# A change to a kernel

A Trainium2 kernel in raw Bass. Each change is traced through the code before it is run; then its result is given, and at the end why.

## The inputs

The reference program's inputs, by name, type and shape:

~~~text
x: float32 [8, 256, 256]
ctx_2048: float32 [8, 1601, 256]
mask_BxS2_bk0: bool [8, 1601]
L0_xattn_wq: float32 [256, 2048]
L0_xattn_wk: float32 [256, 512]
L0_xattn_wv: float32 [256, 512]
L0_xattn_wo: float32 [2048, 256]
L0_xattn_wk_ctx: float32 [256, 512]
L0_xattn_wv_ctx: float32 [256, 512]
L0_xattn_q_norm_w: float32 [128]
L0_xattn_k_norm_w: float32 [128]
L0_ffn_gate: float32 [8, 256]
L0_ffn_expert_bias: float32 [8]
L0_ffn_w1: float32 [8, 128, 256]
L0_ffn_w2: float32 [8, 256, 128]
L0_ffn_w3: float32 [8, 128, 256]
L0_ffn_shared_w1: float32 [128, 256]
L0_ffn_shared_w2: float32 [256, 128]
L0_ffn_shared_w3: float32 [128, 256]
L1_ffn_router_w: float32 [256, 8]
L1_ffn_gate_w: float32 [8, 256, 512]
L1_ffn_up_w: float32 [8, 256, 512]
L1_ffn_down_w: float32 [8, 512, 256]
~~~

## The kernel

This version passes the check below. Parts that the changes do not touch are left out, as marked.

~~~python
# ... lines 1 to 3 stand in the diff
F32 = mybir.dt.float32
F32R = mybir.dt.float32r
BF16 = mybir.dt.bfloat16
U32 = mybir.dt.uint32
U8 = mybir.dt.uint8
ALU = mybir.AluOpType
ACT = mybir.ActivationFunctionType
AX = mybir.AxisListType
P = 128
B, L, D = 8, 256, 256
T = 1601
NH, NKV, HD = 16, 4, 128
GRP = NH // NKV
DC = D // P
TOK = B * L
NT = TOK // P
QT = L // P
CT = -(-T // P)
TP = CT * P
KB = QT + CT
NK = KB * P
NKV_USED = QT * P + T
BG = B * NKV
NEG = -1.0e30
ROW = 1.0 / HD
E0, H0 = 8, 128
# ... lines 30 to 32 left out
def scope(ctx, nc):
    sems = []
    def sb(name, shape, dt=F32):
        return ctx.enter_context(nc.sbuf_tensor(name, shape, dt))
    def psum(name, shape, dt=F32):
        return ctx.enter_context(nc.psum_tensor(name, shape, dt))
    def sem(name):
        sems.append(ctx.enter_context(nc.semaphore(name)))
        return sems[-1]
    def clear(error, *_):
# ... lines 43 to 45 left out
        with nc.Block() as block:
            @block.gpsimd
            def _(pool):
                first = 0
# ... lines 50 to 57 left out
NORM_TILES = 4
NORM_PARTS = NT // NORM_TILES
# ... lines 60 to 64 left out
    tiles = range(part * NORM_TILES, (part + 1) * NORM_TILES)
# ... lines 66 to 70 left out
def norm_rstd(nc, pool, mean_var, rstd, half, memory, part):
    _, var_eps, _, var_ready, eps_added, rstd_ready = memory
    tiles = slice(part * NORM_TILES, (part + 1) * NORM_TILES)
    pool.wait_ge(var_ready, (part + 1) * NORM_TILES)
    nc.gpsimd.tensor_scalar(var_eps[:, tiles], mean_var[:, tiles, 1], LN_EPS, 1.0, ALU.add, ALU.mult).then_inc(eps_added, 1)
    pool.wait_ge(eps_added, part + 1)
    nc.gpsimd.tensor_tensor(rstd[:, tiles], var_eps[:, tiles], half[:, 0:NORM_TILES], ALU.pow).then_inc(rstd_ready, 1)
# ... lines 78 to 81 left out
X_TILES = NT // X_PARTS
# ... lines 83 to 85 left out
    sb, _, sem = scope(ctx, nc)
# ... lines 87 to 95 left out
        sb, psum, sem = scope(ctx, nc)
        stats = sb("stats1", [P, NT, 6])
        var_eps = sb("var_eps1", [P, NT])
        w_raw = sb("w1_raw", [P, DC, W1])
# ... lines 100 to 105 left out
        xn = sb("xn1", [P, 2, D])
        xt_hi = sb("xt1_hi", [P, 2, DC, P], F32R)
        xt_lo = sb("xt1_lo", [P, 2, DC, P], F32R)
# ... lines 109 to 129 left out
        stats_ready, var_ready, eps_added, rstd_ready = sem("stats1s"), sem("var1s"), sem("eps1s"), sem("rstd1s")
        w_hi_done, w_lo_done, w2_hi_done = sem("w1_hi_done"), [sem(f"w1_lo_done{j}") for j in range(WPIECES)], sem("w2_hi_done")
        table_ready = sem("table_ready")
        xn_ready, xt_ready = sem("xn1_ready"), sem("xt1_ready")
        xt_hi_done, xt_lo_done = sem("xt1_hi_done"), sem("xt1_lo_done")
# ... lines 135 to 204 left out
                def high(t):
                    act.wait_ge(xt_ready, t + 1)
                    if t >= 2:
                        act.wait_ge(proj_done, (t - 1) * GRAN)
                        act.wait_ge(v_done, t - 1)
                    nc.scalar.activation(xt_hi[:, t % 2, :, :], ps_x[:, 0:D].rearrange("p (c n) -> p c n", c=DC),
                                         ACT.Copy).then_inc(xt_hi_done, 1)
# ... lines 212 to 267 left out
                def normalise(t):
                    dve.wait_ge(rstd_ready, t + 1)
                    if t >= 2:
                        dve.wait_ge(xt_ready, t - 1)
                    nc.vector.tensor_scalar(xn[:, t % 2, :], x_sb[:, t, :], mean_var[:, t, 0:1], rstd[:, t:t + 1],
                                            ALU.subtract, ALU.mult).then_inc(xn_ready, 1)
                def low(t):
                    dve.wait_ge(xt_hi_done, t + 1)
                    if t >= 2:
                        dve.wait_ge(proj_done, (t - 1) * GRAN)
                        dve.wait_ge(v_done, t - 1)
                    nc.vector.tensor_tensor(xt_lo[:, t % 2, :, :], ps_x[:, 0:D].rearrange("p (c n) -> p c n", c=DC),
                                            xt_hi[:, t % 2, :, :].bitcast(F32), ALU.subtract).then_inc(xt_lo_done, 1)
# ... lines 281 to 402 left out
                def transpose_x(t):
                    pe.wait_ge(xn_ready, t + 1)
                    if t:
                        pe.wait_ge(xt_lo_done, t)
                    for c in range(DC):
                        last = nc.tensor.transpose(ps_x[:, c * P:c * P + P], xn[:, t % 2, c * P:c * P + P], ident[:, :])
                    last.then_inc(xt_ready, 1)
# ... lines 410 to 462 left out
    _, _, _, kq_loaded, v_loaded, wo_hi, wo_lo, first, (kq_hi, kq_lo, vv_hi, vv_lo) = operands[:9]
# ... lines 464 to 468 left out
        sb, psum, sem = scope(ctx, nc)
# ... lines 470 to 490 left out
        t_done, k_copied, v_copied, store_begun = sem("t2_done"), sem("k2_copied"), sem("v2_copied"), sem("store2_begun")
# ... lines 492 to 547 left out
                def high(i, p):
                    j, before = pair_place(i, p)
                    act.wait_ge(c_loaded[j], 16 * (before + 1))
                    if positive((i * 2 + p - 1) * 2):
                        act.wait_ge(v_done, (i * 2 + p - 1) * 2)
                    nc.scalar.activation(c_hi[:, j, :, :, :], c_raw[:, j, :, :].rearrange("p t (c n) -> p t c n", c=DC), ACT.Copy).then_inc(c_hi_done, 1)
# ... lines 554 to 612 left out
                def low(i, p):
                    j, _ = pair_place(i, p)
                    dve.wait_ge(c_hi_done, i * 2 + p + 1)
                    if positive((i * 2 + p - 1) * 2):
                        dve.wait_ge(v_done, (i * 2 + p - 1) * 2)
                    nc.vector.tensor_tensor(c_lo[:, j, :, :, :], c_raw[:, j, :, :].rearrange("p t (c n) -> p t c n", c=DC),
                                            c_hi[:, j, :, :, :].bitcast(F32), ALU.subtract).then_inc(c_lo_done, 1)
# ... lines 620 to 625 left out
                def normalise(i, t):
                    dve.wait_ge(rms_done, i * TB + t + 1)
                    if positive(i * TB + t - TB + 1):
                        dve.wait_ge(t_done, i * TB + t - TB + 1)
                    nc.vector.tensor_tensor(normed[:, t % TB, :].rearrange("p (h d) -> p h d", h=NKV),
                                            ps_k[:, t % TB, :].rearrange("p (h d) -> p h d", h=NKV),
                                            rms[:, t % TB, :].unsqueeze(2).to_broadcast([P, NKV, HD]), ALU.mult).then_inc(normed_done, 1)
# ... lines 633 to 755 left out
PC = 512
PB = 4
# ... lines 758 to 761 left out
OPERANDS = (("q", [P, GRP, L]), ("k", [P, NK]), ("v", [P, KB * HD]))
# ... lines 763 to 767 left out
    sb, _, sem = scope(ctx, nc)
    first = [sb(f"{name}_{part}0", shape, F32R) for name, shape in OPERANDS for part in ("hi", "lo")]
# ... lines 770 to 779 left out
    cols = slice(x * PC, min((x + 1) * PC, KB * HD))
# ... lines 781 to 796 left out
def attention(nc, q_dram, k_dram, v_dram, r_dram, x_sb, ident, ident_bf, mask_bf, ctx_operands, operands):
    _, _, _, kq_loaded, v_loaded, wo_hi, wo_lo, first, (kq_hi, kq_lo, vv_hi, vv_lo), _, q_scaled = operands
    with ExitStack() as ctx:
        sb, psum, sem = scope(ctx, nc)
        second = [sb(f"{name}_{part}1", shape, F32R) for name, shape in OPERANDS for part in ("hi", "lo")]
        q_hi, q_lo, k_hi, k_lo, v_hi, v_lo = zip(first, second)
        w2_hi, w2_lo, _, c_hi, c_lo = ctx_operands[:5]
        prob = [ctx_operands[-1]] + [sb(f"prob{n}", [P, NK]) for n in range(1, PB)]
# ... lines 805 to 811 left out
        ps_s = psum("ps_s", [P, 4, PC])
        ps_t = psum("ps_t", [P, 2, PC])
        ps_o = psum("ps_o", [P, 2, PC])
        scores_ready = sem("scores_ready")
        max_ready = sem("max_ready")
        neg_max_ready = sem("neg_max_ready")
        exp_done = sem("exp_done")
# ... lines 819 to 833 left out
        with nc.Block() as block:
# ... lines 835 to 1066 left out
            def _(pe):
# ... lines 1068 to 1114 left out
                def project(i, u):
# ... lines 1116 to 1118 left out
                    for h in range(GRP):
                        hh = bass.ds((i % 2) * (BODY_IT * GRP) + gi * GRP + h, 1)
                        a_hi, a_lo = o_hi[:, (u // 2) % 2, h, :], o_lo[:, (u // 2) % 2, h, :]
# ... lines 1122 to 1158 left out
NG = NT // GT
EXP_FLOOR = -44.0
# ... lines 1161 to 1173 stand in the diff
        bias = sb("bias4", [P, E0])
        xn = sb("xn4", [P, NT, D])
        xt = sb("xt4", [P, DC, TOK])
        score = sb("score4", [P, NT, E0])
        biased = sb("biased4", [P, NT, E0])
# ... lines 1179 to 1181 left out
        first = sb("first4", [P, NT, E0])
# ... lines 1183 to 1197 left out
        act_bf = sb("act4_bf", [P, 2, N], BF16)
        y_bf = sb("y4_bf", [P, 2, 2 * D], BF16)
# ... lines 1200 to 1211 stand in the diff
        xn_ready, xt_ready, xt_copied = sem("xn4s"), sem("xt4s"), sem("xt4_copied")
        logits, score_exps, score_dens, scored, added = sem("logits4"), sem("score_exp4s"), sem("score_den4s"), sem("scored4"), sem("biased4s")
# ... lines 1214 to 1219 left out
        h1_copied, h3_copied, exp_ready, den_ready, log_ready, inv_ready = sem("h1_4_copied"), sem("h3_4_copied"), sem("exp4s"), sem("den4s"), sem("log_den4s"), sem("inv4s")
# ... lines 1221 to 1224 left out
        with nc.Block() as block:
            @block.sync
            def _(sp):
# ... lines 1228 to 1232 left out
                for e in range(E0):
# ... lines 1234 to 1236 left out
                    sp.dma_start(w_raw[:, 2, e, :], w2_dram[e]).then_inc(w_loaded[e], 16)
                def turn(k):
# ... lines 1239 to 1241 left out
                    sp.sem_inc(turn_begun, 1)
# ... lines 1243 to 1248 stand in the diff
            def _(pool):
                for part in range(NORM_PARTS):
                    norm_rstd(nc, pool, mean_var, rstd, half, norm, part)
                for e in range(E0):
# ... lines 1253 to 1255 left out
                def scale(k):
# ... lines 1257 to 1260 left out
                    for t in range(GT):
                        tile = i * GT + t
                        nc.gpsimd.tensor_scalar(xb[:, k % XB_RING, t * D:(t + 1) * D], xn[:, tile, :], weight[:, tile, e:e + 1], 1.0,
                                                ALU.mult, ALU.mult).then_inc(xb_ready, 1)
                pool.wait_ge(xn_ready, NT)
                pool.wait_ge(weighted, 1)
                for k in range(STEPS0):
                    scale(k)
# ... lines 1269 to 1274 stand in the diff
                    act.wait_ge(xt_ready, g + 1)
                    nc.scalar.activation(xt[:, :, g * 2 * P:(g + 1) * 2 * P].rearrange("p c (t n) -> p c t n", t=2),
                                         turned[g % 4].rearrange("p (t c n) -> p c t n", t=2, c=DC), ACT.Copy).then_inc(xt_copied, 1)
# ... lines 1278 to 1284 left out
                def copy_y(k):
                    act.wait_ge(y_done, 2 * k + 1)
                    if k:
                        act.wait_ge(summed, 2 * (k - 1) + 1)
                    nc.scalar.activation(y_bf[:, 0, :], ps_y[:, 0, :], ACT.Copy).then_inc(y_copied[0], 1)
# ... lines 1290 to 1317 left out
                for k in range(STEPS0):
                    inverse(k)
                    if k + 2 < STEPS0:
                        exponential(k + 2)
                    if k >= 2:
# ... lines 1323 to 1328 stand in the diff
            def _(dve):
                def choose():
                    dve.wait_ge(score_exps, 1)
                    nc.vector.tensor_scalar(score_den[:, :, :], score_exp[:, :, :], 1.0, None, ALU.add).then_inc(score_dens, 1)
# ... lines 1333 to 1384 left out
                def copy_y(k):
                    dve.wait_ge(y_done, 2 * k + 2)
                    if k:
                        dve.wait_ge(summed, 2 * k)
                    nc.vector.tensor_copy(y_bf[:, 1, :], ps_y[:, 1, :]).then_inc(y_copied[1], 1)
# ... lines 1390 to 1412 left out
                for k in range(STEPS0):
# ... lines 1414 to 1417 left out
                    if k + 1 < STEPS0:
                        denominator(k + 1)
                    if k % E0 == 3 and k > E0:
                        dve.wait_ge(x_added, 2 * (k // E0))
# ... lines 1422 to 1431 stand in the diff
                def turn(g):
                    pe.wait_ge(xn_ready, 2 * g + 2)
# ... lines 1434 to 1496 left out
                def sums(k):
                    for h in range(2):
                        pe.wait_ge(y_copied[h], k + 1)
                        for t in range(2):
                            last = add(2 * h + t, ident_bf[:, :], y_bf[:, h, t * D:t * D + D], last=k % E0 == E0 - 1)
                        last.then_inc(summed, 1)
# ... lines 1503 to 1516 left out
                for k in range(STEPS0):
                    if k + 4 < STEPS0:
                        hidden_1(k + 4)
                    if k + 3 < STEPS0:
# ... lines 1521 to 1523 left out
                    if k % E0 == 2 and k > E0:
# ... lines 1525 to 1556 stand in the diff
        neg_max = sb("neg_max5", [P, 4])
        piece_sum = sb("piece_sum5", [P, 2, SL])
# ... lines 1559 to 1575 stand in the diff
            return not (last and n >= UB)
        def wait_low(engine, b, x):
            if b < 2:
# ... lines 1579 to 1642 stand in the diff
                    nc.gpsimd.tensor_tensor(r_lo[:, b % 2, lo:hi, :], raw_r[:, lo:hi, :], r_hi[:, b % 2, lo:hi, :].bitcast(F32),
                                            ALU.subtract).then_inc(rl_done, 1)
                def normalise(i, v):
                    tile = i * UB + v
                    pool.wait_ge(xt_ready, tile - 1)
                    nc.gpsimd.tensor_scalar(xn[:, v % 2, :], x_sb[:, tile, :], mean_var[:, tile, 0:1], rstd_scaled[:, tile:tile + 1],
# ... lines 1649 to 1659 stand in the diff
                            if not (last and u >= 2):
                                split_r(i, u // 2 + 1, x)
# ... lines 1662 to 1664 left out
                body(LAST, True)
# ... lines 1666 to 1684 stand in the diff
                            act.wait_ge(sum_ready, i * UB + n - 1)
                    nc.scalar.activation(prob[:, n % 2, lo:hi], prob[:, n % 2, lo:hi], ACT.Exp, bias=neg_max[:, n % 4:n % 4 + 1],
                                         accum_out=piece_sum[:, n % 2, p:p + 1]).then_inc(exp_done, 1)
                def high(i, u, c):
# ... lines 1689 to 1694 left out
                def high_x(i, v):
                    act.wait_ge(xt_ready, i * UB + v + 1)
                    if positive((i * UB + v - 1) * SL):
                        act.wait_ge(scores_ready, (i * UB + v - 1) * SL)
                    nc.scalar.activation(xt_hi[:, v % 2, :, :], ps_o[:, v % 2, D:2 * D].rearrange("p (c n) -> p c n", c=DC), ACT.Copy).then_inc(xt_hi_done, 1)
                def store_rows(i, u):
                    at = i * UB + u
# ... lines 1702 to 1723 stand in the diff
                            if exists(u + (s + 1) // SL, last):
                                high(i, u + (s + 1) // SL, (s + 1) % SL)
                            if exists(u + 1, last):
                                exp(i, u + 1, s)
# ... lines 1728 to 1745 left out
            def _(dve):
                def normalise(i, v):
                    tile = bass.ds(i * UB + v, 1)
                    if positive(i * UB + v - 1):
                        dve.wait_ge(xt_ready, i * UB + v - 1)
                    nc.vector.tensor_scalar(xn[:, v % 2, :], x_sb[:, tile, :].rearrange("p a n -> p (a n)"),
                                            mean_var[:, tile, 0], rstd_scaled[:, tile], ALU.subtract, ALU.mult).then_inc(xn_ready, 1)
                def low_x(i, v):
                    dve.wait_ge(xt_hi_done, i * UB + v + 1)
                    if positive((i * UB + v - 1) * SL):
                        dve.wait_ge(scores_ready, (i * UB + v - 1) * SL)
                    nc.vector.tensor_tensor(xt_lo[:, v % 2, :, :], ps_o[:, v % 2, D:2 * D].rearrange("p (c n) -> p c n", c=DC),
                                            xt_hi[:, v % 2, :, :].bitcast(F32), ALU.subtract).then_inc(xt_lo_done, 1)
                def penalty(i, b):
# ... lines 1760 to 1768 stand in the diff
                        dve.wait_ge(pt_ready, (i * UB + n - 2) * SL + p + 1)
                    dve.wait_ge(scores_ready, (i * UB + n) * SL + p + 1)
                    nc.vector.tensor_tensor_reduce(prob[:, n % 2, lo:hi], ps_s[:, p, 0:hi - lo], pen[:, (n // 2) % 2, lo:hi], 1.0, 4.0 * NEG,
                                                   ALU.add, ALU.max, piece_max[:, n % 2, p:p + 1]).then_inc(max_ready, 1)
                def negative_maximum(i, n):
                    dve.wait_ge(max_ready, (i * UB + n + 1) * SL)
# ... lines 1775 to 1785 left out
                def low(i, u, c):
# ... lines 1787 to 1791 left out
                    nc.vector.tensor_tensor(pt_lo[:, k % RINGC, 0:w], ps_t[:, k % 2, 0:w], pt_hi[:, k % RINGC, 0:w].bitcast(F32),
                                            ALU.subtract).then_inc(lo_done, 1)
                def add_x(i, u):
                    tile = bass.ds(i * UB + u, 1)
                    dve.wait_ge(inv_ready, i * UB + u + 1)
# ... lines 1797 to 1840 stand in the diff
                            if s < SL - 1 and exists(u + (s + 2) // SL, last):
                                low(i, u + (s + 2) // SL, (s + 2) % SL)
                            if exists(u + 2, last):
                                piece_maximum(i, u + 2, s)
                            if s == 0:
                                inverse_sum(i, u)
                            if s == 1:
                                if positive(i * UB + u):
                                    add_x(i, u - 1) if u else add_x(i - 1, UB - 1)
                                if u % 2 == 0 and not last:
                                    penalty(i, u // 2 + 2)
                            if s == 2 and exists(u + 3, last):
# ... lines 1853 to 1858 stand in the diff
                for i in range(1, LAST):
# ... lines 1860 to 1863 left out
            def _(pe):
                def transpose_x(i, v):
# ... lines 1866 to 1871 left out
                    if positive(i * UB + v - 1):
                        pe.wait_ge(xt_lo_done, i * UB + v - 1)
                    for c in range(DC):
# ... lines 1875 to 1897 stand in the diff
                    if positive(i * UB * SL + k - 1):
                        pe.wait_ge(lo_done, i * UB * SL + k - 1)
                    for n, blk in enumerate(blocks(c)):
                        last = nc.tensor.transpose(ps_t[:, k % 2, n * P:n * P + P], prob[:, u % 2, blk * P:blk * P + P], ident[:, :])
                    last.then_inc(pt_ready, 1)
                def products(i, u, c):
# ... lines 1904 to 1913 left out
                    out = ps_o[:, u % 2, 0:D]
                    for n, blk in enumerate(blocks(c)):
                        p_hi, p_lo = pt_hi[:, k % RINGC, n * P:n * P + P], pt_lo[:, k % RINGC, n * P:n * P + P]
                        nc.tensor.matmul(out, p_hi, r_hi[:, b, blk, :], start=blk == 0, stop=False)
# ... lines 1918 to 1926 stand in the diff
                transpose_x(0, 2)
# ... lines 1928 to 1945 left out
def route_to_slots(nc, x_sb, router_dram, weights_dram, weights, w_loaded, mean_var, rstd, half, ident, upper_bf, ones_bf, iota,
                   read_at, write_at, fact, expert_of):
    with ExitStack() as ctx:
        sb, psum, sem = scope(ctx, nc)
        norm = norm_memory(sb, sem, "norm4")
        router = sb("router6", [P, DC, E1])
        xn = sb("xn6", [P, NT, D])
# ... lines 1953 to 1964 left out
        end = sb("end6", [P, E1])
# ... lines 1966 to 1989 left out
        xn_ready, xt_ready, xt_copied, logits, scored = sem("xn6s"), sem("xt6s"), sem("xt6_copied"), sem("logits6"), sem("scored6")
# ... lines 1991 to 2148 left out
        sb, psum, sem = scope(ctx, nc)
        xg = sb("xg7", [P, RING, D])
        xn = sb("xn7", [P, 2, D])
# ... lines 2152 to 2164 left out
        xn_ready, xt_ready, xt_copied, gate_done, up_done = sem("xn7s"), sem("xt7s"), sem("xt7_copied"), sem("gate7"), sem("up7")
# ... lines 2166 to 2257 left out
                def normalise(s):
                    dve.wait_ge(gathered[s % RING], 16 * (s // RING + 1))
                    if s >= 2:
                        dve.wait_ge(xt_ready, s - 1)
                    nc.vector.tensor_scalar(xn[:, s % 2, :], xg[:, s % RING, :], fact[:, 1, s:s + 1], fact[:, 2, s:s + 1],
                                            ALU.subtract, ALU.mult).then_inc(xn_ready, 1)
# ... lines 2264 to 2288 left out
def program(nc, x_dram, ctx_dram, ctx_t_dram, mask_dram, wq, wk, wv, wo, wk_ctx, wv_ctx, q_norm_w, k_norm_w,
# ... lines 2290 to 2295 left out
    x_rows = nc.dram_tensor("x_rows_scratch", (TOK, D), F32).ap()
    with ExitStack() as ctx:
        sb, _, sem = scope(ctx, nc)
        x_sb = sb("x_sb", [P, NT, D])
        ident = sb("ident", [P, P])
        ident_bf = sb("ident_bf", [P, P], BF16)
        iota = sb("iota", [P, P])
# ... lines 2303 to 2305 left out
        half = sb("half", [P, 64])
        mean_var = sb("mean_var", [P, NT, 2])
        rstd = sb("rstd", [P, NT])
# ... lines 2309 to 2312 left out
        with ExitStack() as context_ctx:
            ctx_operands = context_operands(context_ctx, nc)
            self_projections(nc, x_sb, x_dram.rearrange("b (t p) d -> p (b t) d", p=P), ((iota, iota_dram), (upper, upper_dram), (causal, causal_dram)), consts_loaded,
                             (wq, wk, wv), rope_dram, q_norm_w, k_norm_w, q_dram, k_dram, v_dram, ctx_t_dram, (wk_ctx, wv_ctx), ctx_operands,
                             mean_var, rstd, half, half_made, ident, ident_dram, sq_sum)
            with ExitStack() as attention_ctx:
                operands = attention_operands(attention_ctx, nc)
                context_projections(nc, ctx_t_dram, k_norm_w, wo, q_dram, k_dram, v_dram, r_dram, half, ident,
                                    ((ident_bf, ident), (upper_bf, upper), (causal_bf, causal)), (consts_loaded, 48), ones_bf,
# ... lines 2322 to 2330 stand in the diff
        read_at = sb("read_at", [P, ESLOTS], U32)
# ... lines 2332 to 2360 left out
        ("ident", np.eye(P, dtype=np.float32)), ("iota", np.tile(np.arange(P, dtype=np.float32), (P, 1))),
# ... lines 2362 to 2372 left out
~~~

## The check

Each version is built for the chip and then run in the instruction-level simulator with its race detector on. The run must end, and the outputs must be finite and agree with the reference within bounds. A version can fail by a data race, a semaphore race, a deadlock, NaN or inf, wrong values, a read of memory that it has not written, or a refusal by the build. The simulator fills memory that was never written with NaN and refuses most reads of bytes that still belong to an earlier tile.

## Change 1, to the kernel above

~~~diff
--- before.py
+++ after.py
@@ -1,3 +1,4 @@
+from collections import namedtuple
 from contextlib import ExitStack
 import concourse.bass as bass
 from concourse import mybir
@@ -1161,13 +1162,62 @@
 SHARED = NG
 STEPS0 = NG * E0
 XB_RING, XBT_RING = 4, 4
-def moe_two_of_eight(nc, x_sb, norm_next, gate_dram, bias_dram, w1_dram, w3_dram, w2_dram, sw1_dram, sw3_dram, sw2_dram,
+MEM_KEYS = CT * P
+MEM_PIECES = [(0, 3), (3, 6), (6, 9), (9, CT)]
+MemoryOperands = namedtuple("MemoryOperands", [
+    "area", "keys", "mask", "pen", "rstd_scaled", "xn", "xt_hi", "xt_lo", "ps_s", "t_loaded", "r_loaded", "m_loaded", "th_done", "tl_first",
+    "pen_ready", "scaled", "xn_ready", "xt_ready", "xt_hi_done", "xt_lo_done", "scores_ready"])
+def memory_operands(ctx, nc):
+    sb, psum, sem = scope(ctx, nc)
+    return MemoryOperands(
+        area=sb("area5", [P, 2 * CT * D]), keys=sb("keys5_even", [P, 2, DC, MEM_KEYS], F32R), mask=sb("mask5", [P, 2, T], U8), pen=sb("pen5", [P, 2, T], BF16),
+        rstd_scaled=sb("rstd5", [P, NT]), xn=sb("xn5", [P, 2, D]), xt_hi=sb("xt5_hi", [P, 2, DC, P], F32R), xt_lo=sb("xt5_lo", [P, 2, DC, P], F32R),
+        ps_s=psum("ps_s5", [P, len(MEM_PIECES), 512]), t_loaded=[sem(f"t5_loaded{x}") for x in range(4)], r_loaded=[sem(f"r5_loaded{x}") for x in range(4)],
+        m_loaded=[sem(f"m5_loaded{j}") for j in range(2)], th_done=sem("t5_hi"), tl_first=sem("t5_lo_first"), pen_ready=sem("pen5s"), scaled=sem("rstd5s"),
+        xn_ready=sem("xn5s"), xt_ready=sem("xt5s"), xt_hi_done=sem("xt5_his"), xt_lo_done=sem("xt5_los"), scores_ready=sem("scores5"))
+def raw_keys(m):
+    return m.area[:, 0:CT * D].rearrange("p (t n) -> p t n", t=CT)
+def raw_rows(m):
+    return m.area[:, CT * D:2 * CT * D].rearrange("p (t n) -> p t n", t=CT)
+def piece_cols(p):
+    return MEM_PIECES[p][0] * P, min(MEM_PIECES[p][1] * P, T)
+def keys_of_piece(w, b, x):
+    return w[b % 2][:, :, MEM_PIECES[x][0] * P:MEM_PIECES[x][1] * P].rearrange("p c (t n) -> p t c n", n=P)
+def raw_of_piece(m, x):
+    return raw_keys(m)[:, MEM_PIECES[x][0]:MEM_PIECES[x][1], :].rearrange("p t (c n) -> p t c n", c=DC)
+def load_mask(sp, mask_dram, m, b, j):
+    sp.dma_start(m.mask[:, j, :], mask_dram[bass.ds(b, 1), :].to_broadcast([P, T])).then_inc(m.m_loaded[j], 16)
+def load_keys(sp, ctx_t_dram, m, b, x):
+    lo, hi = MEM_PIECES[x]
+    sp.dma_start(raw_keys(m)[:, lo:hi, :], ctx_t_dram[bass.ds(b * CT + lo, hi - lo)].rearrange("t p c n -> p t (c n)")).then_inc(m.t_loaded[x], 16)
+def load_rows(sp, ctx_dram, m, b, x):
+    lo, hi = MEM_PIECES[x]
+    sp.dma_start(raw_rows(m)[:, lo:hi, :], ctx_dram[bass.ds(b, 1), lo * P:hi * P, :].rearrange("a (t p) d -> p (a t) d", p=P)).then_inc(m.r_loaded[x], 16)
+def scale_rstd(nc, dve, rstd, rstd_ready, m, first, end):
+    dve.wait_ge(rstd_ready, end)
+    tiles = slice(first * NORM_TILES, end * NORM_TILES)
+    nc.vector.tensor_scalar(m.rstd_scaled[:, tiles], rstd[:, tiles], float(D) ** -0.5, None, ALU.mult).then_inc(m.scaled, 1)
+def make_penalty(nc, m, b):
+    nc.vector.tensor_scalar(m.pen[:, b % 2, :], m.mask[:, b % 2, :], -NEG, NEG, ALU.mult, ALU.add).then_inc(m.pen_ready, 1)
+def score_piece(nc, m, t_hi, t_lo, n, b, p):
+    lo, hi = piece_cols(p)
+    hi += (hi - lo) % 2
+    out = m.ps_s[:, p, 0:hi - lo]
+    for c in range(DC):
+        a_hi, a_lo = m.xt_hi[:, n % 2, c, :], m.xt_lo[:, n % 2, c, :]
+        k_hi, k_lo = t_hi[b % 2][:, c, lo:hi], t_lo[b % 2][:, c, lo:hi]
+        nc.tensor.matmul(out, a_hi, k_hi, start=c == 0, stop=False)
+        nc.tensor.matmul(out, a_hi, k_lo, start=False, stop=False)
+        last = nc.tensor.matmul(out, a_lo, k_hi, start=False, stop=c == DC - 1)
+    last.then_inc(m.scores_ready, 1)
+AHEAD = 3
+def moe_two_of_eight(nc, memory, ctx_t_dram, ctx_dram, mask_dram, x_sb, norm_next, gate_dram, bias_dram, w1_dram, w3_dram, w2_dram, sw1_dram, sw3_dram, sw2_dram,
                      mean_var, rstd, half, ident, ident_bf, iota):
     with ExitStack() as ctx:
         sb, psum, sem = scope(ctx, nc)
         N = GT * P
         norm = norm_memory(sb, sem, "norm2")
-        w_raw = sb("w4_raw", [P, 3, E0, D])
+        w_raw = memory.area[:, 0:3 * E0 * D].rearrange("p (n e d) -> p n e d", n=3, e=E0)
         w_bf = sb("w4_bf", [P, 3, E0, D], BF16)
         sw = sb("w4_shared", [P, 3, D])
         gate = sb("gate4", [P, DC, E0])
@@ -1200,12 +1250,12 @@
         score_exp = sb("score_exp4", [P, NT, E0])
         score_den = sb("score_den4", [P, NT, E0])
         ps_acc = psum("ps_acc4", [P, 2, 512])
-        ps_h1 = psum("ps_h1_4", [P, 2, 512])
-        ps_h3 = psum("ps_h3_4", [P, 2, 512])
+        ps_h1, ps_h3 = memory.ps_s[:, 0:2, :], memory.ps_s[:, 2:4, :]
         ps_y = psum("ps_y4", [P, 2, 512])
         pair_h1, pair_h3 = (ps_h1[:, 0, :], ps_h1[:, 1, :]), (ps_h3[:, 0, :], ps_h3[:, 1, :])
         turned = [ps_h1[:, 0, :], ps_h3[:, 0, :], ps_h3[:, 1, :], ps_y[:, 1, :]]
         ps_logits = ps_y[:, 0, 0:NT * E0]
+        first_x = [ps_h1[:, 0, v * D:(v + 1) * D].rearrange("p (c n) -> p c n", c=DC) for v in range(2)]
         w_loaded = [sem(f"w4_loaded{e}") for e in range(E0)]
         sw_loaded, gate_loaded = sem("sw4_loaded"), sem("gate4_loaded")
         w_cast = sem("w4_cast")
@@ -1243,6 +1293,20 @@
                     sp.dma_start(xbt[:, k % XBT_RING, :, :], xb[:, k % XB_RING, :], transpose=True).then_inc(xbt_loaded[k % XBT_RING], 16)
                 for k in range(STEPS0):
                     turn(k)
+                    if k == 8:
+                        sp.wait_ge(w_cast, 3 * E0)
+                    if k >= 8 and k % 2 == 0:
+                        x = k // 2 - 4
+                        if x < 4:
+                            load_keys(sp, ctx_t_dram, memory, 0, x)
+                        elif x < 6:
+                            load_mask(sp, mask_dram, memory, x - 4, x - 4)
+                        elif x < 10:
+                            load_rows(sp, ctx_dram, memory, 0, x - 6)
+                for x in range(4):
+                    sp.wait_ge(memory.th_done, x + 1)
+                    sp.wait_ge(memory.tl_first, x + 1)
+                    load_keys(sp, ctx_t_dram, memory, 1, x)
                 for j in range(XBT_RING):
                     sp.wait_ge(xbt_loaded[j], 16 * (STEPS0 // XBT_RING))
             @block.gpsimd
@@ -1269,6 +1333,13 @@
                     if k % E0 == 0 and k > E0:
                         norm_rstd(nc, pool, mean_var, rstd, half, norm_next, k // E0 - 2)
                 norm_rstd(nc, pool, mean_var, rstd, half, norm_next, NG - 2)
+                keys_hi, keys_lo = [memory.keys[:, 0]], [memory.keys[:, 1]]
+                for x in range(4):
+                    pool.wait_ge(memory.t_loaded[x], 16)
+                    nc.gpsimd.tensor_copy(keys_of_piece(keys_hi, 0, x), raw_of_piece(memory, x)).then_inc(memory.th_done, 1)
+                    pool.wait_ge(memory.th_done, x + 1)
+                    nc.gpsimd.tensor_tensor(keys_of_piece(keys_lo, 0, x), raw_of_piece(memory, x),
+                                            keys_of_piece(keys_hi, 0, x).bitcast(F32), ALU.subtract).then_inc(memory.tl_first, 1)
             @block.scalar
             def _(act):
                 for g in range(PAIRS):
@@ -1323,6 +1394,10 @@
                         copy_y(k - 2)
                     if k + 2 < STEPS0:
                         copy_h3(k + 2)
+                    if k == STEPS0 - 2:
+                        act.wait_ge(memory.xt_ready, 2)
+                        for v in range(2):
+                            nc.scalar.activation(memory.xt_hi[:, v, :, :], first_x[v], ACT.Copy).then_inc(memory.xt_hi_done, 1)
                 for k in (STEPS0 - 2, STEPS0 - 1):
                     copy_y(k)
             @block.vector
@@ -1422,10 +1497,24 @@
                         norm_mean_var(nc, dve, x_sb, mean_var, norm_next, k // E0 - 1)
                     if k >= 2:
                         copy_y(k - 2)
+                    if k == STEPS0 - 5:
+                        scale_rstd(nc, dve, rstd, norm_next[-1], memory, 0, 2)
+                    if k == STEPS0 - 4:
+                        dve.wait_ge(memory.scaled, 1)
+                        for v in range(2):
+                            nc.vector.tensor_scalar(memory.xn[:, v, :], x_sb[:, v, :], mean_var[:, v, 0:1], memory.rstd_scaled[:, v:v + 1],
+                                                    ALU.subtract, ALU.mult).then_inc(memory.xn_ready, 1)
+                    if k == STEPS0 - 1:
+                        dve.wait_ge(memory.xt_hi_done, 2)
+                        for v in range(2):
+                            nc.vector.tensor_tensor(memory.xt_lo[:, v, :, :], first_x[v], memory.xt_hi[:, v, :, :].bitcast(F32),
+                                                    ALU.subtract).then_inc(memory.xt_lo_done, 1)
                     silu(k)
                     gated(k)
-                for k in (STEPS0 - 2, STEPS0 - 1):
-                    copy_y(k)
+                copy_y(STEPS0 - 2)
+                dve.wait_ge(memory.m_loaded[0], 16)
+                make_penalty(nc, memory, 0)
+                copy_y(STEPS0 - 1)
                 add_x(NG - 1)
             @block.tensor
             def _(pe):
@@ -1525,32 +1614,39 @@
                         shared_outputs(k // E0)
                     if k >= 2:
                         sums(k - 2)
+                    if k == STEPS0 - 3:
+                        pe.wait_ge(memory.xn_ready, 2)
+                        pe.wait_ge(h1_copied, STEPS0 - 1)
+                        for v in range(2):
+                            for c in range(DC):
+                                last = nc.tensor.transpose(first_x[v][:, c, :], memory.xn[:, v, c * P:c * P + P], ident[:, :])
+                            last.then_inc(memory.xt_ready, 1)
+                def first_scores(p):
+                    pe.wait_ge(memory.xt_lo_done, 2)
+                    pe.wait_ge(memory.tl_first, p + 1)
+                    score_piece(nc, memory, [memory.keys[:, 0]], [memory.keys[:, 1]], 0, 0, p)
                 outputs(STEPS0 - 1)
-                for k in (STEPS0 - 2, STEPS0 - 1):
-                    sums(k)
-def memory_attention(nc, x_sb, norm, ctx_t_dram, ctx_dram, mask_dram, x_rows, rows_written, mean_var, rstd, half, ident):
+                sums(STEPS0 - 2)
+                first_scores(0)
+                sums(STEPS0 - 1)
+                pe.wait_ge(h1_copied, STEPS0)
+                pe.wait_ge(h3_copied, STEPS0)
+                for p in range(1, AHEAD):
+                    first_scores(p)
+def memory_attention(nc, memory, x_sb, norm, ctx_t_dram, ctx_dram, mask_dram, x_rows, rows_written, mean_var, rstd, half, ident):
     UB = 2 * QT
     NB = NT // UB
     LAST = NB - 1
-    KP = CT * P
-    SL = 4
+    SL = len(MEM_PIECES)
     RINGC = 4
-    PIECES = [(0, 3), (3, 6), (6, 9), (9, CT)]
     with ExitStack() as ctx:
         sb, psum, sem = scope(ctx, nc)
-        raw_t = sb("raw_t5", [P, CT, DC * P])
-        raw_r = sb("raw_r5", [P, CT, D])
-        mask = sb("mask5", [P, 2, T], U8)
-        pen = sb("pen5", [P, 2, T], BF16)
-        t_hi = sb("t_hi5", [P, 2, DC, KP], F32R)
-        t_lo = sb("t_lo5", [P, 2, DC, KP], F32R)
+        raw_r, pen, rstd_scaled, xn, xt_hi, xt_lo, ps_s = raw_rows(memory), memory.pen, memory.rstd_scaled, memory.xn, memory.xt_hi, memory.xt_lo, memory.ps_s
+        keys_odd = sb("keys5_odd", [P, 2, DC, MEM_KEYS], F32R)
+        t_hi, t_lo = [memory.keys[:, 0], keys_odd[:, 0]], [memory.keys[:, 1], keys_odd[:, 1]]
         r_hi = sb("r_hi5", [P, 2, CT, D], F32R)
         r_lo = sb("r_lo5", [P, 2, CT, D], F32R)
-        rstd_scaled = sb("rstd5", [P, NT])
-        xn = sb("xn5", [P, 2, D])
-        xt_hi = sb("xt5_hi", [P, 2, DC, P], F32R)
-        xt_lo = sb("xt5_lo", [P, 2, DC, P], F32R)
-        prob = sb("prob5", [P, 2, KP])
+        prob = sb("prob5", [P, 2, MEM_KEYS])
         pt_hi = sb("pt5_hi", [P, RINGC, 512], F32R)
         pt_lo = sb("pt5_lo", [P, RINGC, 512], F32R)
         piece_max = sb("piece_max5", [P, 2, SL])
@@ -1559,17 +1655,15 @@
         row_sum = sb("row_sum5", [P, 2])
         inv_row = sb("inv_row5", [P, 2])
         inv_sum = sb("inv_sum5", [P, 2])
-        ps_s = psum("ps_s5", [P, SL, 512])
         ps_t = psum("ps_t5", [P, 2, 512])
         ps_o = psum("ps_o5", [P, 2, 512])
         EARLY = NORM_PARTS - 1
-        t_loaded, r_loaded, m_loaded = [sem(f"t5_loaded{x}") for x in range(4)], [sem(f"r5_loaded{x}") for x in range(4)], [sem(f"m5_loaded{j}") for j in range(2)]
-        th_done, tl_done, rh_done, rl_done = sem("t5_hi"), sem("t5_lo"), sem("r5_hi"), sem("r5_lo")
-        tl_first, xn_pool = sem("t5_lo_first"), sem("xn5_pool")
-        mask_begun, store_begun = sem("mask5_begun"), sem("store5_begun")
-        zeroed, pen_ready, scaled = sem("zeroed5"), sem("pen5s"), sem("rstd5s")
-        xn_ready, xt_ready, xt_hi_done, xt_lo_done = sem("xn5s"), sem("xt5s"), sem("xt5_his"), sem("xt5_los")
-        scores_ready, max_ready, neg_max_ready, exp_done = sem("scores5"), sem("max5"), sem("neg_max5s"), sem("exp5")
+        t_loaded, r_loaded, m_loaded, th_done, tl_first = memory.t_loaded, memory.r_loaded, memory.m_loaded, memory.th_done, memory.tl_first
+        pen_ready, scaled, xn_ready, xt_ready, xt_hi_done, xt_lo_done = memory.pen_ready, memory.scaled, memory.xn_ready, memory.xt_ready, memory.xt_hi_done, memory.xt_lo_done
+        scores_ready = memory.scores_ready
+        tl_done, rh_done, rl_done, xn_pool = sem("t5_lo"), sem("r5_hi"), sem("r5_lo"), sem("xn5_pool")
+        mask_begun, store_begun, zeroed = sem("mask5_begun"), sem("store5_begun"), sem("zeroed5")
+        max_ready, neg_max_ready, exp_done = sem("max5"), sem("neg_max5s"), sem("exp5")
         sum_ready, recip_ready, inv_ready = sem("sum5"), sem("recip5"), sem("inv5")
         pt_ready, hi_done, lo_done, pv_done, x_added = sem("pt5"), sem("pt5_his"), sem("pt5_los"), sem("pv5"), sem("x5_added")
         def exists(n, last):
@@ -1579,64 +1673,40 @@
                 engine.wait_ge(tl_first, b * 4 + x + 1)
             else:
                 engine.wait_ge(tl_done, (b - 2) * 4 + x + 1)
-        def cols(p):
-            return PIECES[p][0] * P, min(PIECES[p][1] * P, T)
         def blocks(c):
-            return range(*PIECES[c])
-        def keys_of_piece(w, b, x):
-            return w[:, b % 2, :, PIECES[x][0] * P:PIECES[x][1] * P].rearrange("p c (t n) -> p t c n", n=P)
+            return range(*MEM_PIECES[c])
         with nc.Block() as block:
             @block.sync
             def _(sp):
-                def load_mask(b, j):
-                    sp.dma_start(mask[:, j, :], mask_dram[bass.ds(b, 1), :].to_broadcast([P, T])).then_inc(m_loaded[j], 16)
-                def load_t(b, x):
-                    lo, hi = PIECES[x]
-                    sp.dma_start(raw_t[:, lo:hi, :], ctx_t_dram[bass.ds(b * CT + lo, hi - lo)].rearrange("t p c n -> p t (c n)")).then_inc(t_loaded[x], 16)
-                def load_r(b, x):
-                    lo, hi = PIECES[x]
-                    sp.dma_start(raw_r[:, lo:hi, :], ctx_dram[bass.ds(b, 1), lo * P:hi * P, :].rearrange("a (t p) d -> p (a t) d", p=P)).then_inc(r_loaded[x], 16)
-                for x in range(4):
-                    load_t(0, x)
-                for j in range(2):
-                    load_mask(j, j)
-                for x in range(4):
-                    load_r(0, x)
-                for x in range(4):
-                    sp.wait_ge(th_done, x + 1)
-                    wait_low(sp, 0, x)
-                    load_t(1, x)
                 def both(i, more):
                     for j in range(2):
                         for x in range(4):
                             if more:
                                 sp.wait_ge(th_done, (i * 2 + j + 1) * 4 + x + 1)
                                 wait_low(sp, i * 2 + j + 1, x)
-                                load_t(i * 2 + j + 2, x)
+                                load_keys(sp, ctx_t_dram, memory, i * 2 + j + 2, x)
                             if more or j == 0:
                                 sp.wait_ge(rh_done, (i * 2 + j) * 4 + x + 1)
                                 sp.wait_ge(rl_done, (i * 2 + j) * 4 + x + 1)
-                                load_r(i * 2 + j + 1, x)
+                                load_rows(sp, ctx_dram, memory, i * 2 + j + 1, x)
                         if more:
                             sp.wait_ge(pen_ready, i * 2 + j + 1)
                             sp.sem_inc(mask_begun, 1)
-                            load_mask(i * 2 + j + 2, j)
+                            load_mask(sp, mask_dram, memory, i * 2 + j + 2, j)
                 for i in range(LAST):
                     both(i, True)
                 both(LAST, False)
             @block.gpsimd
             def _(pool):
-                nc.gpsimd.memset(prob[:, :, T:KP], 0.0).then_inc(zeroed, 1)
-                norm_rstd(nc, pool, mean_var, rstd, half, norm, EARLY)
+                nc.gpsimd.memset(prob[:, :, T:MEM_KEYS], 0.0).then_inc(zeroed, 1)
                 def split_t(i, b, x):
-                    lo, hi = PIECES[x]
                     pool.wait_ge(th_done, (i * 2 + b) * 4 + x + 1)
                     if positive((i * 2 + b - 2) * 2 * SL + 2 * SL):
                         pool.wait_ge(scores_ready, (i * 2 + b - 1) * 2 * SL)
-                    nc.gpsimd.tensor_tensor(keys_of_piece(t_lo, b, x), raw_t[:, lo:hi, :].rearrange("p t (c n) -> p t c n", c=DC),
+                    nc.gpsimd.tensor_tensor(keys_of_piece(t_lo, b, x), raw_of_piece(memory, x),
                                             keys_of_piece(t_hi, b, x).bitcast(F32), ALU.subtract).then_inc(tl_done, 1)
                 def split_r(i, b, x):
-                    lo, hi = PIECES[x]
+                    lo, hi = MEM_PIECES[x]
                     pool.wait_ge(rh_done, (i * 2 + b) * 4 + x + 1)
                     if positive((i * 2 + b - 1) * 2 * SL):
                         pool.wait_ge(pv_done, (i * 2 + b - 1) * 2 * SL)
@@ -1649,11 +1719,14 @@
                                             ALU.subtract, ALU.mult).then_inc(xn_pool, 1)
                 for x in range(4):
                     split_r(0, 0, x)
-                pool.wait_ge(scaled, 2)
                 def body(i, last):
+                    if i == 1:
+                        pool.wait_ge(scaled, 2)
                     for u in range(UB):
                         if exists(u + 4, last):
                             normalise(i, u + 4)
+                        if i == 0 and u == 2:
+                            norm_rstd(nc, pool, mean_var, rstd, half, norm, EARLY)
                         for x in (2 * (u % 2), 2 * (u % 2) + 1):
                             if not last:
                                 split_t(i, u // 2 + 2, x)
@@ -1666,19 +1739,19 @@
             @block.scalar
             def _(act):
                 def split_t(i, b, x):
-                    lo, hi = PIECES[x]
+                    lo, hi = MEM_PIECES[x]
                     act.wait_ge(t_loaded[x], (i * 2 + b + 1) * 16)
                     if positive((i * 2 + b - 1) * 2 * SL):
                         act.wait_ge(scores_ready, (i * 2 + b - 1) * 2 * SL)
-                    nc.scalar.activation(keys_of_piece(t_hi, b, x), raw_t[:, lo:hi, :].rearrange("p t (c n) -> p t c n", c=DC), ACT.Copy).then_inc(th_done, 1)
+                    nc.scalar.activation(keys_of_piece(t_hi, b, x), raw_of_piece(memory, x), ACT.Copy).then_inc(th_done, 1)
                 def split_r(i, b, x):
-                    lo, hi = PIECES[x]
+                    lo, hi = MEM_PIECES[x]
                     act.wait_ge(r_loaded[x], (i * 2 + b + 1) * 16)
                     if positive((i * 2 + b - 1) * 2 * SL):
                         act.wait_ge(pv_done, (i * 2 + b - 1) * 2 * SL)
                     nc.scalar.activation(r_hi[:, b % 2, lo:hi, :], raw_r[:, lo:hi, :], ACT.Copy).then_inc(rh_done, 1)
                 def exp(i, n, p):
-                    lo, hi = cols(p)
+                    lo, hi = piece_cols(p)
                     if p == 0:
                         act.wait_ge(neg_max_ready, i * UB + n + 1)
                         if positive(i * UB + n - 1):
@@ -1702,22 +1775,21 @@
                     act.wait_ge(x_added, at + 1)
                     act.sem_inc(store_begun, 1)
                     act.dma_start(x_rows[bass.ds(at * P, P), :], x_sb[:, bass.ds(at, 1), :].rearrange("p a n -> p (a n)")).then_inc(rows_written, 16)
-                split_t(0, 0, 0)
-                high_x(0, 0)
-                split_t(0, 0, 1)
-                high_x(0, 1)
-                split_t(0, 0, 2)
-                split_t(0, 0, 3)
-                for x in range(4):
-                    split_r(0, 0, x)
+                split_r(0, 0, 0)
                 split_t(0, 1, 0)
+                split_t(0, 1, 1)
+                split_r(0, 0, 1)
                 act.wait_ge(zeroed, 1)
-                for p in range(SL):
-                    exp(0, 0, p)
-                    if p + 1 < SL:
-                        split_t(0, 1, p + 1)
+                exp(0, 0, 0)
+                exp(0, 0, 1)
+                split_t(0, 1, 2)
+                high(0, 0, 0)
+                exp(0, 0, 2)
                 high_x(0, 2)
-                high(0, 0, 0)
+                split_r(0, 0, 2)
+                exp(0, 0, 3)
+                split_t(0, 1, 3)
+                split_r(0, 0, 3)
                 def body(i, last):
                     for u in range(UB):
                         for s in range(SL):
@@ -1760,9 +1832,9 @@
                     dve.wait_ge(m_loaded[b % 2], 16 * (i + b // 2 + 1))
                     if positive((i * 2 + b - 1) * 2 * SL):
                         dve.wait_ge(max_ready, (i * 2 + b - 1) * 2 * SL)
-                    nc.vector.tensor_scalar(pen[:, b % 2, :], mask[:, b % 2, :], -NEG, NEG, ALU.mult, ALU.add).then_inc(pen_ready, 1)
+                    make_penalty(nc, memory, b)
                 def piece_maximum(i, n, p):
-                    lo, hi = cols(p)
+                    lo, hi = piece_cols(p)
                     if p == 0 and n % 2 == 0:
                         dve.wait_ge(pen_ready, i * 2 + n // 2 + 1)
                     if positive((i * UB + n - 2) * SL + p + 1):
@@ -1797,44 +1869,28 @@
                     dve.wait_ge(pv_done, (i * UB + u + 1) * SL)
                     x_t = x_sb[:, tile, :].rearrange("p a n -> p (a n)")
                     nc.vector.scalar_tensor_tensor(x_t, ps_o[:, u % 2, 0:D], inv_sum[:, u % 2:u % 2 + 1], x_t, ALU.mult, ALU.add).then_inc(x_added, 1)
-                def scale_rstd(first, end):
-                    dve.wait_ge(norm[-1], end)
-                    tiles = slice(first * NORM_TILES, end * NORM_TILES)
-                    nc.vector.tensor_scalar(rstd_scaled[:, tiles], rstd[:, tiles], float(D) ** -0.5, None, ALU.mult).then_inc(scaled, 1)
-                scale_rstd(0, EARLY)
-                dve.wait_ge(scaled, 1)
-                normalise(0, 0)
-                normalise(0, 1)
-                norm_mean_var(nc, dve, x_sb, mean_var, norm, EARLY)
                 def low_t(b, x):
-                    lo, hi = PIECES[x]
                     dve.wait_ge(th_done, b * 4 + x + 1)
-                    nc.vector.tensor_tensor(keys_of_piece(t_lo, b, x), raw_t[:, lo:hi, :].rearrange("p t (c n) -> p t c n", c=DC),
+                    nc.vector.tensor_tensor(keys_of_piece(t_lo, b, x), raw_of_piece(memory, x),
                                             keys_of_piece(t_hi, b, x).bitcast(F32), ALU.subtract).then_inc(tl_first, 1)
-                low_t(0, 0)
-                low_x(0, 0)
-                low_t(0, 1)
-                low_x(0, 1)
-                penalty(0, 0)
-                low_t(0, 2)
-                piece_maximum(0, 0, 0)
-                low_t(0, 3)
-                for p in range(1, SL):
+                for p in range(SL):
                     piece_maximum(0, 0, p)
                 negative_maximum(0, 0)
-                scale_rstd(EARLY, NORM_PARTS)
                 normalise(0, 2)
-                for p in range(SL):
-                    piece_maximum(0, 1, p)
+                low_t(1, 0)
+                piece_maximum(0, 1, 0)
+                piece_maximum(0, 1, 1)
+                low_t(1, 1)
+                low(0, 0, 0)
+                piece_maximum(0, 1, 2)
+                low_x(0, 2)
+                piece_maximum(0, 1, 3)
                 negative_maximum(0, 1)
-                low_t(1, 0)
+                low(0, 0, 1)
+                low_t(1, 2)
                 penalty(0, 1)
-                low_x(0, 2)
                 normalise(0, 3)
-                for x in range(1, SL):
-                    low_t(1, x)
-                low(0, 0, 0)
-                low(0, 0, 1)
+                low_t(1, 3)
                 def body(i, last):
                     for u in range(UB):
                         for s in range(SL):
@@ -1853,6 +1909,10 @@
                                 low_x(i, u + 3)
                         if exists(u + 2, last):
                             negative_maximum(i, u + 2)
+                        if i == 0 and u == 1:
+                            norm_mean_var(nc, dve, x_sb, mean_var, norm, EARLY)
+                        if i == 0 and u == 3:
+                            scale_rstd(nc, dve, rstd, norm[-1], memory, 2, NORM_PARTS)
                         if exists(u + 1, last):
                             low(i, u + 1, 1)
                 body(0, False)
@@ -1875,23 +1935,14 @@
                         last = nc.tensor.transpose(ps_o[:, v % 2, D + c * P:D + c * P + P], xn[:, v % 2, c * P:c * P + P], ident[:, :])
                     last.then_inc(xt_ready, 1)
                 def scores(i, n, p):
-                    b = (n // 2) % 2
-                    lo, hi = cols(p)
-                    hi += (hi - lo) % 2
+                    b = n // 2
                     if p == 0:
                         pe.wait_ge(xt_lo_done, i * UB + n + 1)
                     if n % 2 == 0:
                         wait_low(pe, i * 2 + n // 2, p)
                     if positive((i * UB + n - 1) * SL + p + 1):
                         pe.wait_ge(max_ready, (i * UB + n - 1) * SL + p + 1)
-                    out = ps_s[:, p, 0:hi - lo]
-                    for c in range(DC):
-                        a_hi, a_lo = xt_hi[:, n % 2, c, :], xt_lo[:, n % 2, c, :]
-                        k_hi, k_lo = t_hi[:, b, c, lo:hi], t_lo[:, b, c, lo:hi]
-                        nc.tensor.matmul(out, a_hi, k_hi, start=c == 0, stop=False)
-                        nc.tensor.matmul(out, a_hi, k_lo, start=False, stop=False)
-                        last = nc.tensor.matmul(out, a_lo, k_hi, start=False, stop=c == DC - 1)
-                    last.then_inc(scores_ready, 1)
+                    score_piece(nc, memory, t_hi, t_lo, n, b, p)
                 def transposes(i, u, c):
                     k = u * SL + c
                     pe.wait_ge(exp_done, (i * UB + u) * SL + c + 1)
@@ -1918,9 +1969,7 @@
                         nc.tensor.matmul(out, p_hi, r_lo[:, b, blk, :], start=False, stop=False)
                         last = nc.tensor.matmul(out, p_lo, r_hi[:, b, blk, :], start=False, stop=blk == CT - 1)
                     last.then_inc(pv_done, 1)
-                for v in range(2):
-                    transpose_x(0, v)
-                for p in range(SL):
+                for p in range(AHEAD, SL):
                     scores(0, 0, p)
                 for p in range(SL):
                     scores(0, 1, p)
@@ -2322,9 +2371,12 @@
                                     sq_sum, ctx_operands, operands)
                 attention(nc, q_dram, k_dram, v_dram, r_dram, x_sb, ident, ident_bf, causal_bf, ctx_operands, operands)
         norm_next = norm_memory(sb, sem, "norm3")
-        moe_two_of_eight(nc, x_sb, norm_next, gate, expert_bias, w1, w3, w2, sw1, sw3, sw2, mean_var, rstd, half, ident, ident_bf, iota)
         rows_written = sem("rows_written")
-        memory_attention(nc, x_sb, norm_next, ctx_t_dram, ctx_dram, mask_dram, x_rows, rows_written, mean_var, rstd, half, ident)
+        with ExitStack() as memory_ctx:
+            memory = memory_operands(memory_ctx, nc)
+            moe_two_of_eight(nc, memory, ctx_t_dram, ctx_dram, mask_dram, x_sb, norm_next, gate, expert_bias, w1, w3, w2, sw1, sw3, sw2,
+                             mean_var, rstd, half, ident, ident_bf, iota)
+            memory_attention(nc, memory, x_sb, norm_next, ctx_t_dram, ctx_dram, mask_dram, x_rows, rows_written, mean_var, rstd, half, ident)
         gate_sb = sb("gate_w", [P, E1, DC, H1])
         up_sb = sb("up_w", [P, E1, DC, H1])
         down_sb = sb("down_w", [P, E1, HC1, D])
~~~

### Trace

1. Hunks in order.
- Import of `namedtuple`.
- `MemoryOperands` and helpers: `area`, one even pair of key planes, mask, `pen`, `rstd_scaled`, `xn`, `xt_hi/lo`, `ps_s` and their semaphores now outlive both stages. `w_raw` becomes a view of `area`.
- `ps_h1`, `ps_h3` become `ps_s` banks 0-1 and 2-3. `first_x` is a view of bank 0.
- SP in the expert stage loads keys 0, masks 0 and 1, rows 0, then keys 1.
- Pool splits keys 0. ACT, DVE and PE make tiles 0 and 1. PE scores pieces 0 to 2.
- The attention stage drops those prologues, reorders ACT and DVE, and moves the last norm part into `body(0)`.
- `program` opens `memory_ctx` around both stages.

2. Shapes and space. CT = 13, D = 256, so `area` has 2·13·256 = 6656 words. `w_raw` takes 3·8·256 = 6144. Keys use 0..3328 and rows 3328..6656. In attention, `area` equals the old `raw_t` plus `raw_r`, and `keys` plus `keys_odd` (26624 B each) equals the old `t_hi` plus `t_lo`, so nothing grows. In the expert stage growth is 26624+26624+3202+6404+64+3·2048 = 69062 B, less 24576 B for the old `w_raw`: 44486 B. The total there cannot be formed, as several tiles are left out. The visible large ones (`xn4`, `xt4`, `w4_bf`, `x_sb`, rings) leave wide room below 208 KiB.

3. PSUM. Expert stage: `ps_s` 4 + `ps_acc` 2 + `ps_y` 2 = 8 banks. Attention: 4 + `ps_t` 2 + `ps_o` 2 = 8. Both fit.

4. Does a key load overwrite raw weights still being cast? At k = 8, `sp.wait_ge(w_cast, 3 * E0)` waits for 24 before the first load. Loads run k = 8..14 (keys), 16 and 18 (masks), 20..26 (rows), all behind it. The lines incrementing `w_cast` are left out. A total of 24 fits three matrices for each of eight experts, but cannot be confirmed.

5. Keys 0 on Pool. `t_loaded[x]` reaches 16, a copy raises `th_done` to x+1, Pool waits for that and the subtraction raises `tl_first`. Both are SBUF operations, legal on GpSimd, and the wait also covers the warning that consecutive Pool instructions are no barrier between cores. SP loads keys 1 only after `th_done` and `tl_first` reach x+1, so no reader loses raw data and `t_loaded` cannot reach 32 early. That load may cross the stage boundary, but its semaphore and `area` belong to `memory_ctx`. ACT next waits `t_loaded[x]` for (0+1+1)·16 = 32. Closed.

6. Are statistics ready? Taking GT = 4, NG = 4 and STEPS0 = 32, DVE makes new statistics at k = 11, 19, 27. Pool does rstd parts at k = 16, 24 and after the loop. `scale_rstd(..., 0, 2)` at k = 27 waits for rstd 2, which Pool gives at k = 24 from DVE's k = 19 result. There is no cycle. At k = 28 DVE waits `scaled` 1, then writes `xn[0]` and `xn[1]`.

7. PE at k = 29 waits `xn_ready` 2 and `h1_copied` 31. Is bank 0 free? `hidden_1(31)` belongs to the odd bank and `hidden_1(30)` to bank 0, so copies 0..30 suffice if the count is one per step. Should ACT's `exponential(30)` also read this bank, it is issued at ACT k = 28. PE's `sums(27)` waits for `y_copied[0]` 28, from ACT's `copy_y(27)` at k = 29, later on a strict FIFO engine. That closes it as far as printed lines go; the body of the h1 copy is left out.

8. Cycle through `first_x`? ACT at k = 30 does `inverse(30)`, `copy_y(28)`, then waits `xt_ready` 2. PE k = 29 supplies it after `sums(27)`. DVE k = 31 waits `xt_hi_done` 2 after `copy_y(29)`; ACT reaches it without DVE's k = 31. `inverse(31)` follows on ACT and needs `denominator(31)`, from DVE k = 30. No loop forms. ACT and DVE read bank 0 one after the other, through `xt_hi_done`.

9. Early scores. After `outputs(31)` and `sums(30)`, piece 0 overwrites bank 0 only after `xt_lo_done` 2, which follows both readers. Pieces 1 and 2 use banks 1 and 2, after `h1_copied` 32 and `h3_copied` 32. Each group begins with `start=c == 0`, which clears its own bank. Does `first_scores(0)` block DVE? `copy_y(31)` needs only `outputs(31)`, and `make_penalty` needs mask 0, loaded at k = 16. Closed.

10. Counts carried over: `scores_ready` 3, `xt_ready`, `xt_hi_done`, `xt_lo_done` 2, `pen_ready` 1, `tl_first` 4. PE then does piece 3, giving 4, and tile 1 gives 8. `high_x(0,2)` waits 4 and ACT's batch-2 split waits 8. All agree. `b = n // 2` with `t_hi[b % 2]` gives 0,0,1,1, then 0, as the old index did. The last piece is 449 columns widened to 450, within one bank and inside 1664 keys.

11. New ACT and DVE prologue. DVE: maxima of tile 0, negative maximum, `normalise(0,2)`, `low_t(1,0)` (`th_done` 5, second ACT instruction), maxima 0 and 1 of tile 1, `low_t(1,1)`, then `low(0,0,0)`, which needs `high(0,0,0)`. ACT gets there after exps 0 and 1 and key pieces 0..2. PE's transpose needs `exp_done` 1 and `transpose_x(0,2)`, which needs `normalise(0,2)`, already issued. Good. `low_x(0,2)` needs `high_x(0,2)`, behind exp 2, good.

12. `low(0,0,1)` now precedes `low_t(1,2)`. Can that close a loop? It needs PE's `transposes(0,0,1)`. If PE first ran `scores(0,2,2)`, that would wait `tl_first` 7 and hang. PE's order after `transpose_x(0, 2)` is left out. DVE's body handles chunk s+2, so chunks 0 and 1 belong to the prologue, and with that layout the transpose precedes piece 2 of tile 2. ACT gives `high(0,0,1)` first in its body, after waits on loads alone. No loop is shown.

13. Moved last norm part. DVE computes it at the end of u = 1; Pool at u = 2 waits for it, after `normalise(0,6)` with `xt_ready` 5; DVE at u = 3 waits for rstd 4 and scales tiles 8..15. DVE u = 1 needs Pool only through u = 0 and 1 (`low_x(0,4)` from `normalise(0,4)`). DVE u = 2 needs `low_x(0,5)` and batch-2 low keys, from Pool u = 0 and 1. Pool's body 0 reads scaled tiles 4..7, written by the first scale, and `i == 1` waits `scaled` 2 before tile 8. x tiles 12..15 are not yet altered by attention. Closed.

14. Weighing. The riskiest new access is the early score write over `ps_s` bank 0 after `first_x`; `pe.wait_ge(memory.xt_lo_done, 2)` closes it. What stays open is out of sight: the `w_cast` total, the h1 copy count, PE's order after `transpose_x(0, 2)`, and expert-stage space. No printed line shows a fault, so the forecast is a pass.

Verdict before the run: it passes the check (chance of passing: 80 in 100).

### Result

The version passed the check. It also gave the right result on a Trainium2 chip.

## Why change 1 passed

A near version failed with a data race:

~~~text
PsumBankConflict: PSUM bank conflict (core 0): Activation READ(ps_s5) and the earlier PE WRITE(ps_s5) both use PSUM bank 0, partitions 0-31, and nothing orders them: the earlier instruction is PE instruction #16170 and engine Activation is only synchronized with PE instructions through #16168.
Prior Instruction I-45941 :  PE Matmult out=[dt.float32@ps_s5_set+384:[[2048, 128], [1, 128]]] in=[dt.float32@ident_set:[[128, 128], [1, 128]], dt.float32@xn5_set+384:[[512, 128], [1, 128]]] start_tensor_calc=True stop_tensor_calc=True is_transpose=True tile_size=(128, 128) tile_position=(0, 0)  update:S[xt5s]++1
[cut]
~~~

From that version to this one:

~~~diff
--- before.py
+++ after.py
@@ -1396,6 +1396,6 @@
                         copy_h3(k + 2)
                     if k == STEPS0 - 2:
+                        act.wait_ge(memory.xt_ready, 2)
                         for v in range(2):
-                            act.wait_ge(memory.xt_ready, v + 1)
                             nc.scalar.activation(memory.xt_hi[:, v, :, :], first_x[v], ACT.Copy).then_inc(memory.xt_hi_done, 1)
                 for k in (STEPS0 - 2, STEPS0 - 1):
@@ -1506,6 +1506,6 @@
                                                     ALU.subtract, ALU.mult).then_inc(memory.xn_ready, 1)
                     if k == STEPS0 - 1:
+                        dve.wait_ge(memory.xt_hi_done, 2)
                         for v in range(2):
-                            dve.wait_ge(memory.xt_hi_done, v + 1)
                             nc.vector.tensor_tensor(memory.xt_lo[:, v, :, :], first_x[v], memory.xt_hi[:, v, :, :].bitcast(F32),
                                                     ALU.subtract).then_inc(memory.xt_lo_done, 1)
~~~

The easiest place to break is PSUM bank 0 of `ps_s5`. `first_x` puts both tiles there: tile 0 in columns 0 to 255, tile 1 in 256 to 511. PE raises `xt_ready` once per tile, while it goes on to write the same bank. `act.wait_ge(memory.xt_ready, 2)` holds ACT's first read until all four transposes have completed.

The near version waited for `v + 1`. Its message names the PE write at `ps_s5_set+384`, which is tile 1, c = 1, instruction #16170, with Activation synchronized only through #16168. Two transposes per tile make #16168 the last of tile 0. The message prints no address for the read; it is likely `first_x[0]`, since a wait for 2 would have covered #16170.

`dve.wait_ge(memory.xt_hi_done, 2)` does the same between ACT's read of tile 1 and DVE's read of tile 0. No printed run shows that conflict alone (not run).

The deciding rule, that disjoint columns of one bank still conflict, comes from the message (bank 0, partitions 0-31). The Trainium skill's PSUM page agrees: two engines on one bank and quadrant collide whatever the address, reads against reads included. Later, `pe.wait_ge(memory.xt_lo_done, 2)` keeps the first scores behind both tiles' readers.

The trace in hindsight. The forecast was right. Step 8 came nearest: it has ACT wait for `xt_ready` 2 and has ACT and DVE read bank 0 "one after the other, through `xt_hi_done`". It treats the count of 2 as a deadlock question, though, and never asks whether a per-tile wait would collide inside the shared bank. Step 14 ranks the later score write as riskiest.

Two statements are false, though neither changes a verdict. Step 9 says that `copy_y(31)` needs only `outputs(31)`; DVE's copy also waits `summed` 62, from `sums(30)`, which PE issues before `first_scores(0)`. Step 12 says that ACT reaches `high(0,0,1)` after waits on loads alone; between `high(0,0,0)` and it, `high_x(0, 2)` also waits `xt_ready` 3 and `scores_ready` 4, and earlier ACT waits `zeroed` and `neg_max_ready`. None of these needs `low(0,0,1)` or a later DVE instruction. The byte sums, loop trips and the semaphore counts that the trace gives recount correctly.

Steps 4, 7 and 12 rested on left-out lines (the `w_cast` total, the h1 copies, PE's order after `transpose_x(0, 2)`), and step 2's "wide room" was a guess. The build settles the space, and the clean run settles the other three for the simulator.

To carry over. When a change places several tiles in one PSUM bank and quadrant and hands them from engine to engine, check that each consumer's first wait covers the producer's last access to the whole bank, or that the producer's later accesses to that bank wait for that consumer, because a per-tile count does not separate disjoint columns.
